# A change to a kernel

A Trainium2 kernel in Tile. Each change is traced through the code before it is run; then its result is given, and at the end why.

## The inputs

From the reference program:

~~~python
kernel_name = 'mk_seq_preln_d1_jaxref_r4_85541d'
_drawn_inputs = setup_inputs
def setup_inputs(seed: int=0):
    np.random.seed(seed)
    _w = jnp.asarray
    def _L0_attn_setup():
        import jax, jax.numpy as jnp
        import numpy as np
        B, T, D, H = (64, 128, 256, 256)
        key = jax.random.key(seed)
        k1, k2, k3 = jax.random.split(key, 3)
        scale = 0.02
        return {'x': jax.random.normal(k1, (B, T, D), dtype=jnp.float32), 'Wi': jax.random.normal(k2, (H, D), dtype=jnp.float32) * scale, 'bi': jnp.zeros((H,), dtype=jnp.float32), 'Wh': jax.random.normal(k3, (H, H), dtype=jnp.float32) * scale, 'bh': jnp.zeros((H,), dtype=jnp.float32)}
    _L0_attn_in = _L0_attn_setup()
    def _L0_ffn_setup():
        import jax, jax.numpy as jnp
        import numpy as np
        B, T, D = (4, 512, 256)
        H, DH, E, SEL = (8, 64, 5, 2)
        def _topk_mask(logits, k):
            _, idx = jax.lax.top_k(logits, k)
            return jnp.sum(jax.nn.one_hot(idx, logits.shape[-1], dtype=logits.dtype), axis=-2)
        key = jax.random.key(seed)
        ks = jax.random.split(key, 7)
        s = 0.02
        x = jax.random.normal(ks[0], (B, T, D), dtype=jnp.float32)
        Wq = jax.random.normal(ks[1], (D, H * DH), dtype=jnp.float32) * s
        Wk = jax.random.normal(ks[2], (D, H * DH), dtype=jnp.float32) * s
        Ws = jax.random.normal(ks[3], (D, H * E), dtype=jnp.float32) * s
        Wd = jax.random.normal(ks[4], (D, H * E), dtype=jnp.float32) * s
        Wv = jax.random.normal(ks[5], (E, D, DH), dtype=jnp.float32) * s
        Wo = jax.random.normal(ks[6], (E, DH, D), dtype=jnp.float32) * s
        return {'x': x, 'Wq': Wq, 'Wk': Wk, 'Ws': Ws, 'Wd': Wd, 'Wv': Wv, 'Wo': Wo}
    _L0_ffn_in = _L0_ffn_setup()
    _d = {'L0_attn_x': _L0_attn_in['x'], 'L0_attn_Wi': _L0_attn_in['Wi'], 'L0_attn_bi': _L0_attn_in['bi'], 'L0_attn_Wh': _L0_attn_in['Wh'], 'L0_attn_bh': _L0_attn_in['bh'], 'L0_ffn_Wq': _L0_ffn_in['Wq'], 'L0_ffn_Wk': _L0_ffn_in['Wk'], 'L0_ffn_Ws': _L0_ffn_in['Ws'], 'L0_ffn_Wd': _L0_ffn_in['Wd'], 'L0_ffn_Wv': _L0_ffn_in['Wv'], 'L0_ffn_Wo': _L0_ffn_in['Wo']}
    _x0 = _d['L0_attn_x']
    _d['L0_attn_x'] = jax.random.normal(jax.random.fold_in(jax.random.key(seed), 1), (2, 2048, 256), dtype=_x0.dtype)
    del _x0
    return _d
def setup_inputs(seed=0):
    import zlib
    import numpy as np
    out = dict(_drawn_inputs(seed))
    spreads = {'L0_attn_bi': (0.0, 0.1), 'L0_attn_bh': (0.0, 0.1)}
    factors = {'L0_ffn_Wq': 8.0,
     'L0_ffn_Wk': 8.0,
     'L0_ffn_Ws': 7.448,
     'L0_ffn_Wd': 5.795,
     'L0_ffn_Wv': 2.752,
     'L0_ffn_Wo': 2.773}
    for name, (base, spread) in spreads.items():
        noise = np.random.default_rng([zlib.crc32(name.encode()), seed]).standard_normal(out[name].shape)
        drawn = base * np.exp(spread * noise) if base else spread * noise
        out[name] = jnp.asarray(drawn.astype(out[name].dtype))
    for name, factor in factors.items():
        out[name] = (out[name] * factor).astype(out[name].dtype)
    return out
~~~

## The kernel

This version passes the check below. Parts that the changes do not touch are left out, as marked.

~~~python
from contextlib import ExitStack
import concourse.bass as bass
import concourse.tile as tile
from concourse import mybir
from concourse.masks import make_identity
from concourse._compat import with_exitstack
F32 = mybir.dt.float32
I32 = mybir.dt.int32
AF = mybir.ActivationFunctionType
ALU = mybir.AluOpType
AX = mybir.AxisListType
P = 128
EPS = 1e-5
PSUM = bass.MemoryType.PSUM
@with_exitstack
def rnn_then_switchhead_kernel(
# ... lines 17 to 28 left out
    Wo: bass.AP,
    out: bass.AP,
):
    nc = tc.nc
    B, T, D = x.shape
    E, _, DH = Wv.shape
    H = Wq.shape[1] // DH
    KC = D // P
    NCH = T // P
    NP = H // 2
    QB = 512
    NQ = T // QB
    QS = QB // P
    ED = E * DH
    HE = H * E
    SCALE = float(DH) ** -0.5
    const = ctx.enter_context(tc.tile_pool(name="const", bufs=1))
    keep = ctx.enter_context(tc.tile_pool(name="keep", bufs=1))
    rw = ctx.enter_context(ExitStack())
    rconst = rw.enter_context(tc.tile_pool(name="rconst", bufs=1))
    xt = []
    for c in range(NCH):
        t = rconst.tile([P, B, D], F32, tag=f"x{c}", name=f"x{c}")
# ... lines 52 to 58 stand in the diff
            out=xt[c], in_=x.rearrange("b (n s) d -> s n b d", s=NCH)[c]
        )
    load_x(0)
    wi = rconst.tile([P, KC, D], F32, name="wi")
    wh = rconst.tile([P, KC, D], F32, name="wh")
    bias = rconst.tile([P, 2, KC], F32, name="bias")
    bsum = rconst.tile([P, KC], F32, name="bsum")
    nc.scalar.dma_start(out=wi, in_=WiT.rearrange("(c p) h -> p c h", p=P))
    nc.scalar.dma_start(out=wh, in_=WhT.rearrange("(c p) h -> p c h", p=P))
    with nc.allow_non_contiguous_dma(reason="two columns of biases"):
        nc.scalar.dma_start(out=bias[:, 0, :], in_=bi.rearrange("(c p) -> p c", p=P))
        nc.scalar.dma_start(out=bias[:, 1, :], in_=bh.rearrange("(c p) -> p c", p=P))
    ident = const.tile([P, P], F32, name="ident")
# ... lines 72 to 94 stand in the diff
    nc.vector.memset(unit, 1.0)
    den_low = const.tile([P, B * H * NQ], F32, name="den_low")
    xT_of = [keep.tile([P, KC, T], F32, name=f"xT{b}") for b in range(B)]
    gates_of = [keep.tile([P, NCH, 2 * HE], F32, name=f"gates{b}") for b in range(B)]
    gl_of = {}
    def new_logits(b, k):
        gl_of[b, k] = keep.tile([P, NCH // 2, 2 * HE], F32, tag=f"gl{k}", name=f"gl{b}_{k}")
    def stats(dst, src):
        nc.vector.bn_stats(dst[0], src)
        nc.vector.bn_aggr(dst[1], dst[0])
    def roots(pool, var, n, nm):
        got = {}
        def begin():
            v = pool.tile([P, n], F32, tag="rt_v", name=f"v{nm}")
            nc.vector.tensor_scalar(v, var, EPS, None, ALU.add)
            half = pool.tile([P, n], I32, tag="rt_i", name=f"i{nm}")
            nc.vector.tensor_scalar(half, v.bitcast(I32), 1, None, ALU.logical_shift_right)
            y = pool.tile([P, n], I32, tag="rt_y", name=f"y{nm}")
            nc.vector.tensor_scalar(y, half, -1.0, float(0x5F3759DF), ALU.mult, ALU.add)
# ... lines 114 to 135 left out
    HN = NCH // 2
# ... lines 137 to 139 left out
    def choose(pool, scratch, b, c0, nm):
        G = 8 * 2 * H
        got = {}
        def pair(d):
            if d == 1:
                got[0] = pool.tile([P, G, E], F32, tag="rank", bufs=1, name=f"rank{nm}")
            rank = got[0]
            if d == 1:
                nc.scalar.copy(rank, base.unsqueeze(1).to_broadcast([P, G, E]))
            g = gl_of[b, c0 // HN].rearrange("p c (g e) -> p (c g) e", e=E)
            w = E - d
            above = scratch([P, G, w], f"ge{nm}_{d}")
            nc.vector.tensor_tensor(above, g[:, :, 0:w], g[:, :, d:], ALU.is_ge)
            nc.vector.tensor_tensor(rank[:, :, d:], rank[:, :, d:], above, ALU.add)
            nc.vector.tensor_tensor(rank[:, :, 0:w], rank[:, :, 0:w], above, ALU.subtract)
        def settle():
            sg = scratch([P, 8, HE], f"sg{nm}")
            nc.scalar.activation(sg, gl_of[b, c0 // HN][:, :, 0:HE], AF.Sigmoid)
            gt = gates_of[b][:, c0 : c0 + 8, :]
            nc.vector.tensor_scalar(
                gt.rearrange("p c (g e) -> p (c g) e", e=E), got[0], 1.5, None, ALU.is_lt
            )
            nc.vector.tensor_tensor(gt[:, :, 0:HE], gt[:, :, 0:HE], sg, ALU.mult)
        return [lambda d=d: pair(d) for d in range(1, E)] + [settle]
    TOL = 4 * 2.0**-23
    S0 = 2
    apart = const.tile([P, 1], F32, name="apart")
    IN = [(0, 2), (2, 2), (4, 4), (8, 4), (12, 4)]
    OUT = [(0, 8), (8, 4), (12, 4)]
    with tc.tile_pool(name="prep", bufs=2) as pp, tc.tile_pool(
        name="lna", bufs=2
    ) as lnp, tc.tile_pool(name="step", bufs=2) as sp, tc.tile_pool(
        name="ps_f", bufs=2, space=PSUM
    ) as ps_f, tc.tile_pool(name="ps_h", bufs=1, space=PSUM) as ps_h, tc.manual_schedule():
# ... lines 174 to 183 left out
                st = lnp.tile([P, 6], F32, tag="st", name=f"sta{c}_{b}")
# ... lines 185 to 191 left out
            nb = lnp.tile([P, n * B], F32, tag="nb", name=f"nba{g}")
# ... lines 193 to 197 left out
            xn = pp.tile([P, B, D], F32, tag="xn", bufs=3, name=f"xn{c}")
# ... lines 199 to 220 left out
            tp = ps_f.tile([P, KC, B, P], F32, tag="tp", name=f"tpa{c}")
# ... lines 222 to 286 left out
        mv2 = lnp.tile([P, NCH, 2], F32, tag="mv2", bufs=1, name="mv2")
        root_of = {}
        def residual(c):
            tp = ps_f.tile([P, B, KC, P], F32, tag="tp", name=f"tpb{c}")
# ... lines 291 to 297 left out
            st = lnp.tile([P, 6], F32, tag="st2", name=f"stb{c}")
            stats((st, mv2[:, c, :]), xt[c][:, 0, :])
            g = group_out[c]
            c0, n = OUT[g]
# ... lines 302 to 307 left out
            nb = lnp.tile([P, n], F32, tag="nb2", name=f"nbb{g}")
            offset(nb, m[:, :, 0], got["y"])
            root_of[g] = (got["y"], nb)
        def norm(c):
            g = group_out[c]
            r, nb = root_of[g]
            k = c - OUT[g][0]
            xn = pp.tile([P, D], F32, tag="xn2", bufs=4, name=f"xn2_{c}")
# ... lines 316 to 324 left out
        def turn(c):
            xn = made.pop(("n", c))
            tp = ps_f.tile([P, KC, P], F32, tag="px", name=f"tpc{c}")
# ... lines 328 to 330 left out
        def logits(c):
            if c % HN == 0:
                new_logits(0, c // HN)
            pg = ps_h.tile([P, 2 * HE], F32, tag="pg", name=f"pg{c}")
# ... lines 335 to 343 left out
        def compare():
# ... lines 345 to 347 left out
            good = sp.tile([P, KC, B, NS], F32, tag="good", bufs=1, name="good")
            nc.vector.tensor_scalar(good, off, TOL, None, ALU.is_le)
            nc.vector.scalar_tensor_tensor(good, off, -TOL, good, ALU.is_ge, ALU.mult)
            count = sp.tile([P, 1], F32, tag="count", bufs=1, name="count")
            nc.vector.tensor_reduce(
                count, good.rearrange("p c b n -> p (c b n)"), AX.X, ALU.add
            )
            nc.vector.tensor_scalar(apart, count, float(N) - 0.5, None, ALU.is_lt)
        jobs = {}
        for c in range(NCH):
            k = 9 + c // 2 if c < 8 else max(OUT[group_out[c]][0] + OUT[group_out[c]][1] + 1, 9 + c // 2)
            k += (c % 2) if c >= 12 else 0
            jobs.setdefault(k, []).append((norm, c))
            jobs.setdefault(k + 1, []).append((turn, c))
            jobs.setdefault(k + 2, []).append((logits, c))
        for k in range(max(jobs) + 1):
            if k < S:
                step_b(k)
            if 1 <= k <= S:
                residual(k - 1)
            for f, c in jobs.get(k, []):
# ... lines 369 to 399 stand in the diff
            for g in range(4):
                o, d0 = g // 2, h * DH + g % 2 * R
                nc.tensor.matmul(
                    pk[g * R : (g + 1) * R],
                    lhsT=wk[:, kc, d0 : d0 + R],
                    rhs=xc[:, kc, c0 // 2 : (c0 + HC) // 2, o, :],
                    start=kc == 0,
                    stop=kc == KC - 1,
                    tile_position=(0, g * R),
                )
# ... lines 410 to 416 stand in the diff
                nc.tensor.matmul(
                    pq[g * R : (g + 1) * R, :],
                    lhsT=wq[:, kc, d0 : d0 + R],
                    rhs=xT_of[b][:, kc, n * QB : (n + 1) * QB],
                    start=kc == 0,
                    stop=kc == KC - 1,
                    tile_position=(0, g * R),
                )
        q = ap.tile([P, QB], F32, tag="q", name=f"q{i}_{part}")
        qs = ap.tile([P, QB], F32, tag="qs", name=f"qs{i}_{part}")
        nc.scalar.mul(q, pq, -SCALE)
        nc.sync.dma_start(out=qs[0:DH, :], in_=q[DH:P, :])
# ... lines 429 to 453 stand in the diff
            v_of[i] = ap.tile([P, NCH, DH], F32, tag="v", name=f"v{i}")
        w = gates_of[b][:, 4 * part : 4 * part + 4, h * E : (h + 1) * E]
        pr = ap.tile([P, 4, DH, E], F32, tag="pr", bufs=1, name=f"pr{i}_{part}")
        xq = xq_of.pop((i, part))
# ... lines 458 to 465 stand in the diff
        pr = xq_of.pop(("p", i, part))
        nc.vector.tensor_reduce(v_of[i][:, 4 * part : 4 * part + 4, :], pr, AX.X, ALU.add)
# ... lines 468 to 474 stand in the diff
                nc.tensor.matmul(
                    ss[g * R : (g + 1) * R, o, :],
                    lhsT=k_of[i][half, c, g * R : (g + 1) * R],
                    rhs=q_of[i, n][o][half, :],
                    start=True,
                    stop=True,
                    tile_position=(o * DH, g * R),
                )
        return ss
    def stage(t, ss):
        u, c = t // HC, t % HC
        if c == 0:
            part_of[u] = ap.tile([P, HC], F32, tag="part", name=f"part{u}")
        p = ap.tile([P, 2, QB], F32, tag="p", bufs=RING, name=f"p{t}")
        nc.vector.tensor_scalar(
            p, ss, 1.0, None, ALU.mult, ALU.min, accum_out=part_of[u][:, c : c + 1]
        )
        ring[t] = p
        if c == HC - 1:
# ... lines 494 to 517 stand in the diff
        if c == 0:
            o_of[u] = ps_o.tile([P, QH], F32, tag="o", name=f"o{u}")
        for o in range(2):
            for g in range(2):
                nc.tensor.matmul(
                    o_of[u][g * DH : (g + 1) * DH, :],
                    lhsT=v_of[i][:, 2 * c + o, :],
                    rhs=ring[t][:, o, g * QH : (g + 1) * QH],
                    start=c == 0 and o == 0,
                    stop=c == HC - 1 and o == 1,
# ... lines 528 to 752 stand in the diff
    with tc.If(flag > 0):
        with tc.tile_pool(name="fr", bufs=1) as fr, tc.tile_pool(
            name="f2", bufs=2
        ) as f2, tc.tile_pool(name="ps_x", bufs=2, space=PSUM) as ps_x:
            def bank(shape, nm):
                return ps_x.tile(shape, F32, tag="x", name=nm)
            wia = fr.tile([P, KC, D], F32, name="wia")
            wha = fr.tile([P, KC, D], F32, name="wha")
# ... lines 761 to 764 left out
            with nc.allow_non_contiguous_dma(reason="two columns of biases"):
                nc.sync.dma_start(out=ba[:, 0, :], in_=bi.rearrange("(c p) -> p c", p=P))
                nc.sync.dma_start(out=ba[:, 1, :], in_=bh.rearrange("(c p) -> p c", p=P))
            nc.vector.tensor_tensor(bs, ba[:, 0, :], ba[:, 1, :], ALU.add)
# ... lines 769 to 772 left out
            def rows_of(c, nm):
                xa = f2.tile([P, B, D], F32, tag="xa", name=f"xa{nm}{c}")
                nc.sync.dma_start(out=xa, in_=x.rearrange("b (n s) d -> s n b d", s=NCH)[c])
                return xa
            def normal(xa, nm):
                mv = f2.tile([P, B, 2], F32, tag="mva", name=f"mv{nm}")
                for b in range(B):
                    st = f2.tile([P, 6], F32, tag="sta", name=f"st{nm}_{b}")
# ... lines 781 to 784 left out
                xn = f2.tile([P, B, D], F32, tag="xna", name=f"xn{nm}")
# ... lines 786 to 795 left out
            for c in range(NCH):
                xn = normal(rows_of(c, "p"), f"fa{c}")
                tp = bank([P, KC, B, P], f"tpf{c}")
# ... lines 799 to 836 left out
            for k in range(2):
                for b in range(B):
                    new_logits(b, k)
                    for c in range(k * HN, (k + 1) * HN):
# ... lines 841 to 844 left out
                        tp = bank([P, KC, P], f"tpg{b}_{c}")
# ... lines 846 to 852 left out
                        st = f2.tile([P, 6], F32, tag="stb", name=f"stg{b}_{c}")
# ... lines 854 to 857 left out
                        xn = f2.tile([P, D], F32, tag="xnb", name=f"xng{b}_{c}")
                        nc.vector.tensor_scalar(
                            xn, xa, mv[:, 0, 0:1], got["y"], ALU.subtract, ALU.mult
                        )
                        tq = bank([P, KC, P], f"tph{b}_{c}")
                        for kc in range(KC):
                            nc.tensor.transpose(
                                tq[:, kc, :], xn[:, kc * P : (kc + 1) * P], ident
                            )
                        nc.vector.tensor_copy(xT_of[b][:, :, c * P : (c + 1) * P], tq)
                        pg = bank([P, 2 * HE], f"pgf{b}_{c}")
                        pv = bank([P, E, DH], f"pvf{b}_{c}")
                        for kc in range(KC):
                            nc.tensor.matmul(
                                pg,
                                lhsT=xT_of[b][:, kc, c * P : (c + 1) * P],
                                rhs=wsd[:, kc, :],
                                start=kc == 0,
                                stop=kc == KC - 1,
                            )
                        for kc in range(KC):
# ... lines 879 to 885 stand in the diff
                        nc.scalar.copy(gl_of[b, k][:, c % HN, :], pg)
                        xe = f2.tile([P, DH, E], F32, tag="xe", name=f"xe{b}_{c}")
                        nc.scalar.copy(xe, pv.rearrange("p e k -> p k e"))
                        nc.sync.dma_start(out=xvd[b, c // 4][:, c % 4], in_=xe)
                    for f in choose(f2, bank, b, k * HN, f"f{b}_{k}"):
                        f()
        with tc.tile_pool(name="rows", bufs=1) as rows, tc.tile_pool(
            name="row2", bufs=2
        ) as row2, tc.tile_pool(name="ps_a", bufs=1, space=PSUM) as ps_a, tc.tile_pool(
            name="ps_b", bufs=2, space=PSUM
        ) as ps_b:
            for b in range(B):
                nc.sync.dma_start(out=gd[:, :, b, :], in_=gates_of[b])
                ya = rows.tile([P, NCH, E, DH], F32, tag="ya", name=f"ya{b}")
                nc.vector.memset(ya, 0.0)
                with tc.For_i(0, H, 1) as h:
                    wqk = rows.tile([P, 2, KC, DH], F32, tag="wqk", name=f"wqk{b}")
                    gv = rows.tile([P, NCH, E], F32, tag="gv", name=f"gv{b}")
                    gm = rows.tile([P, NCH, E], F32, tag="gm", name=f"gm{b}")
                    for j, W in enumerate((Wq, Wk)):
# ... lines 906 to 925 left out
                    for j, f in enumerate((SCALE, 1.0)):
                        for n in range(NQ):
                            pj = ps_b.tile([DH, QB], F32, tag="pj", name=f"pj{b}_{j}_{n}")
# ... lines 929 to 937 left out
                    for c in range(NCH):
# ... lines 939 to 956 left out
                        for j in range(NCH):
                            pt = ps_b.tile([P, P], F32, tag="pj", name=f"pt{b}_{c}_{j}")
                            nc.tensor.transpose(pt, ea[:, j * P : (j + 1) * P], ident)
                            eT = row2.tile([P, P], F32, tag="eT", name=f"eT{b}_{c}_{j}")
                            nc.scalar.copy(eT, pt)
                            nc.tensor.matmul(
# ... lines 963 to 966 left out
                                stop=j == NCH - 1,
                            )
                        ra = row2.tile([P, 1], F32, tag="ra", name=f"ra{b}_{c}")
                        nc.vector.reciprocal(ra, da)
                        mra = row2.tile([P, E], F32, tag="mra", name=f"mra{b}_{c}")
                        nc.vector.tensor_scalar(mra, gm[:, c, :], ra, None, ALU.mult)
                        pra = row2.tile([P, E, DH], F32, tag="pra", name=f"pra{b}_{c}")
                        nc.vector.tensor_tensor(
                            pra,
                            oa.unsqueeze(1).to_broadcast([P, E, DH]),
                            mra.unsqueeze(2).to_broadcast([P, E, DH]),
                            ALU.mult,
# ... lines 979 to 1000 stand in the diff
def kernel(
    L0_attn_x,
    L0_attn_Wi,
    L0_attn_bi,
    L0_attn_Wh,
    L0_attn_bh,
    L0_ffn_Wq,
    L0_ffn_Wk,
# ... lines 1009 to 1012 left out
):
# ... lines 1014 to 1016 left out
    ins = {
        "x": L0_attn_x,
        "WiT": np.asarray(L0_attn_Wi).T,
        "bi": L0_attn_bi,
        "WhT": np.asarray(L0_attn_Wh).T,
# ... lines 1022 to 1042 left out
~~~

## The check

Each version is built for the chip and then run in the instruction-level simulator with its race detector on. The run must end, and the outputs must be finite and agree with the reference within bounds. A version can fail by a data race, a semaphore race, a deadlock, NaN or inf, wrong values, a read of memory that it has not written, or a refusal by the build. The simulator fills memory that was never written with NaN and refuses most reads of bytes that still belong to an earlier tile. Tile gives a tile its slot at its first write; tiles of one tag take their slots in the order in which the code first writes them, while other ready work may be reordered; a deadlock over slots is found when the kernel is built.

## Change 1, to the kernel above

~~~diff
--- before.py
+++ after.py
@@ -52,7 +52,7 @@
         xt.append(t)
     dram = ctx.enter_context(tc.tile_pool(name="dram", bufs=1, space=bass.MemoryType.DRAM))
     x1d = dram.tile([NCH, P, B, D], F32, name="x1d")
-    yd = dram.tile([B, T // 512, P, 4, E, DH], F32, name="yd")
+    yd = dram.tile([B, T // 512, P, 2, E, 2, DH], F32, name="yd")
     xvd = dram.tile([B, NCH // 4, P, 4, DH, E], F32, name="xvd")
     def load_x(c):
         nc.sync.dma_start(
@@ -72,23 +72,22 @@
     make_identity(nc, ident)
     for c in range(1, NCH):
         load_x(c)
-    wsd = const.tile([P, KC, 2 * HE], F32, name="wsd")
+    wvg = const.tile([P, KC, ED + 2 * HE], F32, name="wvg")
+    wsd = wvg[:, :, ED:]
     nc.scalar.dma_start(out=wsd[:, :, 0:HE], in_=Ws.rearrange("(c p) g -> p c g", p=P))
     nc.scalar.dma_start(out=wsd[:, :, HE:], in_=Wd.rearrange("(c p) g -> p c g", p=P))
     wq = const.tile([P, KC, H * DH], F32, name="wq")
     wk = const.tile([P, KC, H * DH], F32, name="wk")
-    wv = const.tile([P, KC, E, DH], F32, name="wv")
-    wo = const.tile([P, (ED + P - 1) // P, D], F32, name="wo")
+    wo = const.tile([P, E, D], F32, name="wo")
     nc.sync.dma_start(out=wq, in_=Wq.rearrange("(c p) h -> p c h", p=P))
     nc.sync.dma_start(out=wk, in_=Wk.rearrange("(c p) h -> p c h", p=P))
     for kc in range(KC):
         nc.sync.dma_start(
-            out=wv[:, kc], in_=Wv[:, kc * P : (kc + 1) * P, :].rearrange("e p k -> p e k")
+            out=wvg[:, kc, 0:ED].rearrange("p (e k) -> p e k", k=DH),
+            in_=Wv[:, kc * P : (kc + 1) * P, :].rearrange("e p k -> p e k"),
         )
-    wo_rows = Wo.rearrange("e k d -> (e k) d")
-    o_chunks = [(i, min(P, ED - i)) for i in range(0, ED, P)]
-    for i, (r0, n) in enumerate(o_chunks):
-        nc.sync.dma_start(out=wo[0:n, i, :], in_=wo_rows[r0 : r0 + n, :])
+    for g in range(2):
+        nc.sync.dma_start(out=wo[g * DH : (g + 1) * DH], in_=Wo.rearrange("e k d -> k e d"))
     ones32 = const.tile([P, 32], F32, name="ones32")
     nc.vector.memset(ones32, 1.0)
     unit = const.tile([P, 1], F32, name="unit")
@@ -369,31 +368,34 @@
                 f(c)
         compare()
     rw.close()
-    U_T = NCH // 4
-    LE = U_T + 1
-    LAG = U_T + 2
-    RING = 2 * (LAG + 1) + 1
+    RUN = 4
+    U_T = NCH // 2 // RUN
+    LAG = U_T
+    RING = RUN * (LAG + 1) + 2
     TINY = 2.0**-60
     att = ctx.enter_context(ExitStack())
     ap = att.enter_context(tc.tile_pool(name="attn", bufs=2))
-    ps_s = att.enter_context(tc.tile_pool(name="ps_s", bufs=2, space=PSUM))
-    ps_o = att.enter_context(tc.tile_pool(name="ps_o", bufs=2, space=PSUM))
-    ps_m = att.enter_context(tc.tile_pool(name="ps_m", bufs=2, space=PSUM))
+    ps_s = att.enter_context(tc.tile_pool(name="ps_s", bufs=3, space=PSUM))
+    ps_o = att.enter_context(tc.tile_pool(name="ps_o", bufs=1, space=PSUM))
+    ps_m = att.enter_context(tc.tile_pool(name="ps_m", bufs=1, space=PSUM))
     def misc(shape, nm):
         return ps_m.tile(shape, F32, tag="m", name=nm)
+    def wide(nm):
+        return ps_s.tile([P, 2, QB], F32, tag="s", name=nm)
     heads = [(b, h) for b in range(B) for h in range(H)]
     units = [(i, n) for i in range(len(heads)) for n in range(NQ)]
-    NT = len(units) * U_T
+    NU = len(units)
+    HC = NCH // 2
+    NT = NU * HC
     k_of, v_of, q_of, xq_of, y_of = {}, {}, {}, {}, {}
-    ring, part_of, low_of, o_of, es_of = {}, {}, {}, {}, {}
-    HC = NCH // 2
+    ring, part_of, low_of, o_of, es_of, pd_of = {}, {}, {}, {}, {}, {}
     R = 32
     QH = QB // 2
     def keys(i, part):
         b, h = heads[i]
         if part == 0:
             k_of[i] = ap.tile([P, HC, P], F32, tag="k", name=f"k{i}")
-        pk = misc([P, HC // 2, P], f"pk{i}_{part}")
+        pk = wide(f"pk{i}_{part}")[:, 0].rearrange("p (c n) -> p c n", n=P)
         c0 = part * HC
         xc = xT_of[b].rearrange("p k (c o n) -> p k c o n", o=2, n=P)
         for kc in range(KC):
@@ -410,7 +412,7 @@
         nc.scalar.copy(k_of[i][:, c0 // 2 : (c0 + HC) // 2, :], pk)
     def queries(i, part):
         b, h = heads[i]
-        pq = misc([P, QB], f"pq{i}_{part}")
+        pq = wide(f"pq{i}_{part}")[:, 0]
         for kc in range(KC):
             for g in range(4):
                 n, d0 = 2 * part + g // 2, h * DH + g % 2 * R
@@ -429,25 +431,44 @@
         nc.sync.dma_start(out=qs[DH:P, :], in_=q[0:DH, :])
         q_of[i, 2 * part] = (q, qs)
         q_of[i, 2 * part + 1] = (qs, q)
-    def experts(b, c):
-        if c % 4 == 0:
-            xq_of["x", b] = ap.tile([P, 4, DH, E], F32, tag="xw", bufs=1, name=f"xw{b}_{c}")
-        pv = misc([P, E, DH], f"pv{b}_{c}")
-        for kc in range(KC):
-            nc.tensor.matmul(
-                pv.rearrange("p e k -> p (e k)"),
-                lhsT=xT_of[b][:, kc, c * P : (c + 1) * P],
-                rhs=wv[:, kc].rearrange("p e k -> p (e k)"),
-                start=kc == 0,
-                stop=kc == KC - 1,
-            )
-        nc.scalar.copy(xq_of["x", b][:, c % 4], pv.rearrange("p e k -> p k e"))
-        if c % 4 == 3:
-            nc.sync.dma_start(out=xvd[b, c // 4], in_=xq_of["x", b])
+    def experts(b, j):
+        if j % 2 == 0:
+            xq_of["x", b] = ap.tile([P, 4, DH, E], F32, tag="xw", name=f"xw{b}_{j}")
+        xw = xq_of["x", b]
+        lo, hi = (0, ED) if b == 0 else (0, ED + 2 * HE)
+        pv = wide(f"pv{b}_{j}")
+        for o in range(2):
+            c = 2 * j + o
+            for kc in range(KC):
+                nc.tensor.matmul(
+                    pv[:, o, lo:hi],
+                    lhsT=xT_of[b][:, kc, c * P : (c + 1) * P],
+                    rhs=wvg[:, kc, lo:hi],
+                    start=kc == 0,
+                    stop=kc == KC - 1,
+                )
+        nc.scalar.copy(
+            xw[:, 2 * (j % 2) : 2 * (j % 2) + 2],
+            pv[:, :, 0:ED].rearrange("p o (e k) -> p o k e", k=DH),
+        )
+        if b > 0:
+            if 2 * j % HN == 0:
+                new_logits(b, 2 * j // HN)
+            c = 2 * j % HN
+            nc.scalar.copy(gl_of[b, 2 * j // HN][:, c : c + 2, :], pv[:, :, ED:hi])
+        if j % 2:
+            nc.sync.dma_start(out=xvd[b, j // 2], in_=xw)
+            if b == 0:
+                xq_of[0, j // 2] = xw
     def fetch(i, part):
         xq = ap.tile([P, 4, DH, E], F32, tag="xq", bufs=1, name=f"xq{i}_{part}")
         nc.sync.dma_start(out=xq, in_=xvd[heads[i][0], part])
         xq_of[i, part] = xq
+    def gate(i, part):
+        b, h = heads[i]
+        pw = misc([P, 4, E], f"pw{i}_{part}")
+        nc.scalar.copy(pw, gates_of[b][:, 4 * part : 4 * part + 4, h * E : (h + 1) * E])
+        xq_of["w", i, part] = pw
     def mix(i, part):
         b, h = heads[i]
         if part == 0:
@@ -458,8 +479,7 @@
         if i == 0:
             nc.gpsimd.tensor_tensor(pr, xq, w.unsqueeze(2).to_broadcast([P, 4, DH, E]), ALU.mult)
         else:
-            pw = misc([P, 4, E], f"pw{i}_{part}")
-            nc.scalar.copy(pw, w)
+            pw = xq_of.pop(("w", i, part))
             nc.vector.tensor_tensor(pr, xq, pw.unsqueeze(2).to_broadcast([P, 4, DH, E]), ALU.mult)
         xq_of["p", i, part] = pr
     def mix_sum(i, part):
@@ -468,7 +488,7 @@
     def scores(t):
         i, n = units[t // HC]
         c = t % HC
-        ss = ps_s.tile([P, 2, QB], F32, tag="s", name=f"s{t}")
+        ss = wide(f"s{t}")
         for g in range(4):
             for o in range(2):
                 half = slice(o * DH, (o + 1) * DH)
@@ -494,24 +514,27 @@
             one = ap.tile([P, 1], F32, tag="one", name=f"one{u}")
             nc.vector.tensor_reduce(one, part_of.pop(u), AX.X, ALU.min)
             part_of["one", u] = one
-    def turn_low(u):
+    def find_low(u):
         pl = misc([P, P], f"pl{u}")
         nc.tensor.transpose(pl, part_of.pop(("one", u)).to_broadcast([P, P]), ident)
-        part_of["pl", u] = pl
-    def spread_low(u):
         low_of[u] = ap.tile([P, 1], F32, tag="low", name=f"low{u}")
-        nc.vector.tensor_reduce(low_of[u], part_of.pop(("pl", u)), AX.X, ALU.min)
+        nc.vector.tensor_reduce(low_of[u], pl, AX.X, ALU.min)
     def exponential(t):
         nc.scalar.activation(ring[t], ring[t], AF.Exp, scale=-1.0, bias=low_of[t // HC])
     def add_up(t):
         u, c = t // HC, t % HC
-        if c == 0:
-            return
-        if c == 1:
-            es_of[u] = ap.tile([P, 2, QB], F32, tag="es", name=f"es{u}")
-        nc.gpsimd.tensor_tensor(
-            es_of[u], ring[t], ring[t - 1] if c == 1 else es_of[u], ALU.add
-        )
+        if c in (1, 6):
+            e = ap.tile([P, 2, QB], F32, tag=f"es{c}", bufs=2 if c == 1 else 1, name=f"es{u}_{c}")
+            nc.gpsimd.tensor_tensor(e, ring[t], ring[t - 1], ALU.add)
+            es_of[u, c] = e
+        elif c in (2, 3, 7):
+            e = es_of[u, 6 if c == 7 else 1]
+            nc.gpsimd.tensor_tensor(e, e, ring[t], ALU.add)
+        elif c == 4:
+            nc.gpsimd.dma_start(out=es_of[u, 1], in_=ring[t], accum_op=ALU.add)
+    def join(u):
+        e = es_of[u] = es_of.pop((u, 1))
+        nc.gpsimd.tensor_tensor(e, e, es_of.pop((u, 6)), ALU.add)
     def products(t):
         u, c = t // HC, t % HC
         i, _ = units[u]
@@ -528,225 +551,276 @@
                 )
         ring.pop(t)
     def take(u):
-        os = ap.tile([P, QH], F32, tag="os", bufs=1, name=f"os{u}")
+        os = ap.tile([P, QH], F32, tag="os", name=f"os{u}")
         nc.scalar.copy(os, o_of.pop(u))
         o_of["s", u] = os
-    def close(u):
-        i, n = units[u]
-        b, h = heads[i]
-        os, es = o_of.pop(("s", u)), es_of.pop(u)
-        pc = misc([P, QB], f"pc{u}")
-        po = pc[:, 0 : QS * DH].rearrange("p (s k) -> p s k", k=DH)
-        pd = pc[:, QS * DH : QS * (DH + R)]
-        pt = pc[:, QS * (DH + R) :]
-        pr = pt.rearrange("p (s r) -> p s r", r=R)[:, :, 0]
-        for s in range(QH // P):
-            nc.tensor.transpose(
-                pc[:, s * P : (s + 1) * P], os[:, s * P : (s + 1) * P], ident
-            )
-        eq = es.rearrange("p o (s g r) -> p o g s r", g=4, r=R)
+    def add_den(pd, src, begin, end):
+        eq = src.rearrange("p o (s g r) -> p o g s r", g=4, r=R)
         for o in range(2):
             for g in range(4):
                 nc.tensor.matmul(
                     pd[g * R : (g + 1) * R, :],
                     lhsT=ones32,
                     rhs=eq[:, o, g],
-                    start=o == 0,
-                    stop=o == 1,
+                    start=begin and o == 0,
+                    stop=end and o == 1,
                     tile_position=(0, g * R),
                 )
+    def turn_result(u):
+        os = o_of.pop(("s", u))
+        po = pd_of[u][:, 0]
+        for s in range(QH // P):
+            nc.tensor.transpose(
+                po[:, s * P : (s + 1) * P], os[:, s * P : (s + 1) * P], ident
+            )
+    def den_place(u):
+        if u not in pd_of:
+            pd_of[u] = wide(f"pc{u}")
+        return pd_of[u][:, 1, 0:P]
+    def denominator(u):
+        add_den(den_place(u), es_of.pop(u), True, True)
+        turn_result(u)
+    def weigh(u):
+        i, n = units[u]
+        b, h = heads[i]
+        pd, pt = pd_of[u][:, 1, 0:P], pd_of[u][:, 1, P : 2 * P]
+        pr = pt.rearrange("p (s r) -> p s r", r=R)[:, :, 0]
         nc.vector.transpose(pt, pd)
         nc.vector.tensor_scalar(
             pr, pr, TINY, None, ALU.max, ALU.min, accum_out=den_low[:, u : u + 1]
         )
         nc.vector.reciprocal(pr, pr)
         mask = gates_of[b][:, n * QS : (n + 1) * QS, HE + h * E : HE + (h + 1) * E]
-        mr = ap.tile([P, QS, E], F32, tag="mr", name=f"mr{u}")
+        mr = ap.tile([P, 2, E, 2], F32, tag="mr", name=f"mr{u}")
         nc.vector.tensor_tensor(
-            mr.rearrange("p (s g) e -> p g s e", g=2),
-            mask.rearrange("p (g s) e -> p g s e", g=2),
-            pr.rearrange("p (g s) -> p g s", g=2).unsqueeze(3).to_broadcast([P, 2, QS // 2, E]),
+            mr,
+            mask.rearrange("p (g s) e -> p s e g", g=2),
+            pr.rearrange("p (g s) -> p s g", g=2).unsqueeze(2).to_broadcast([P, 2, E, 2]),
             ALU.mult,
         )
-        my = ap.tile([P, QS, E, DH], F32, tag="pro", name=f"pro{u}")
+        o_of["m", u] = mr
+    def masked(u, s0, s1):
+        w = s1 - s0
+        po = pd_of[u][:, 0].rearrange("p (s g k) -> p s g k", g=2, k=DH)
+        if s0 == 0:
+            o_of["p", u] = ap.tile([P, 2, E, 2, DH], F32, tag="pro", name=f"pro{u}")
         nc.vector.tensor_tensor(
-            my,
-            po.unsqueeze(2).to_broadcast([P, QS, E, DH]),
-            mr.unsqueeze(3).to_broadcast([P, QS, E, DH]),
+            o_of["p", u][:, s0:s1],
+            po[:, s0:s1].unsqueeze(2).to_broadcast([P, w, E, 2, DH]),
+            o_of["m", u][:, s0:s1].unsqueeze(4).to_broadcast([P, w, E, 2, DH]),
             ALU.mult,
         )
-        o_of["p", u] = my
-    def recall(u):
-        b, n = heads[units[u][0]][0], units[u][1]
-        y_of[b, n] = ap.tile([P, QS, E, DH], F32, tag="y", name=f"y{b}_{n}")
-        nc.sync.dma_start(out=y_of[b, n], in_=yd[b, n])
+        if s1 == 2:
+            pd_of.pop(u)
     def gather(u):
         i, n = units[u]
         b, h = heads[i]
         my = o_of.pop(("p", u))
-        if h == H - 1:
-            nc.vector.tensor_tensor(y_of[b, n], y_of[b, n], my, ALU.add)
-        elif h == 0:
+        if h == 0:
             nc.sync.dma_start(out=yd[b, n], in_=my)
         else:
             nc.gpsimd.dma_start(out=yd[b, n], in_=my, accum_op=ALU.add)
+    def recall(u):
+        b, n = heads[units[u][0]][0], units[u][1]
+        y_of[b, n] = ap.tile([P, 2, E, 2, DH], F32, tag="xw", name=f"y{b}_{n}")
+        nc.sync.dma_start(out=y_of[b, n], in_=yd[b, n])
+    def join_last(u, s0, s1):
+        b, n = heads[units[u][0]][0], units[u][1]
+        y = y_of[b, n][:, s0:s1]
+        nc.vector.tensor_tensor(y, y, o_of["p", u][:, s0:s1], ALU.add)
     mv2 = ap.tile([P, NCH, 2], F32, tag="mv2", bufs=1, name="mv2b")
     later_of = {}
-    def x_fetch(c, nm):
-        xs = ap.tile([P, D], F32, tag="xs", name=f"xs{nm}{c}")
-        nc.sync.dma_start(out=xs, in_=x1d[c, :, 1, :])
-        later_of[nm, c] = xs
-    def x_stats(c):
-        st = ap.tile([P, 6], F32, tag="st2", name=f"st2_{c}")
-        stats((st, mv2[:, c, :]), later_of.pop(("m", c)))
+    def x_fetch(j, nm):
+        xs = ap.tile([P, 2, D], F32, tag="xs", name=f"xs{nm}{j}")
+        nc.sync.dma_start(
+            out=xs, in_=x1d[2 * j : 2 * j + 2, :, 1, :].rearrange("c p d -> p c d")
+        )
+        later_of[nm, j] = xs
+    def x_stats(j):
+        xs = later_of.pop(("m", j))
+        for o in range(2):
+            st = ap.tile([P, 6], F32, tag="st2", name=f"st2_{j}_{o}")
+            stats((st, mv2[:, 2 * j + o, :]), xs[:, o, :])
     root_got, root_ops = roots(ap, mv2[:, :, 1], NCH, "c")
     def x_offset():
         nb = ap.tile([P, NCH], F32, tag="nb2", bufs=1, name="nb2b")
         offset(nb, mv2[:, :, 0], root_got["y"])
         root_got["nb"] = nb
-    def x_norm(c):
-        xs = later_of.pop(("n", c))
-        xn = ap.tile([P, D], F32, tag="xn2", name=f"xn2b_{c}")
-        nc.scalar.activation(
-            xn,
-            xs,
-            AF.Identity,
-            scale=root_got["y"][:, c : c + 1],
-            bias=root_got["nb"][:, c : c + 1],
+    def x_norm(j):
+        xs = later_of.pop(("n", j))
+        xn = ap.tile([P, 2, D], F32, tag="xn2", bufs=1, name=f"xn2b_{j}")
+        for o in range(2):
+            c = 2 * j + o
+            nc.scalar.activation(
+                xn[:, o, :],
+                xs[:, o, :],
+                AF.Identity,
+                scale=root_got["y"][:, c : c + 1],
+                bias=root_got["nb"][:, c : c + 1],
+            )
+        later_of["x", j] = xn
+    def x_turn(j):
+        xn = later_of.pop(("x", j))
+        tp = wide(f"tpd{j}")[:, :, 0 : KC * P].rearrange("p o (k n) -> p o k n", n=P)
+        for o in range(2):
+            for kc in range(KC):
+                nc.tensor.transpose(tp[:, o, kc, :], xn[:, o, kc * P : (kc + 1) * P], ident)
+        nc.scalar.copy(
+            xT_of[1][:, :, 2 * j * P : (2 * j + 2) * P].rearrange("p k (o n) -> p o k n", n=P), tp
         )
-        later_of["x", c] = xn
-    def x_turn(c):
-        xn = later_of.pop(("x", c))
-        tp = misc([P, KC, P], f"tpd{c}")
-        for kc in range(KC):
-            nc.tensor.transpose(tp[:, kc, :], xn[:, kc * P : (kc + 1) * P], ident)
-        nc.scalar.copy(xT_of[1][:, :, c * P : (c + 1) * P], tp)
-    def x_logits(c):
-        if c % HN == 0:
-            new_logits(1, c // HN)
-        pg = misc([P, 2 * HE], f"pgb{c}")
-        for kc in range(KC):
-            nc.tensor.matmul(
-                pg,
-                lhsT=xT_of[1][:, kc, c * P : (c + 1) * P],
-                rhs=wsd[:, kc, :],
-                start=kc == 0,
-                stop=kc == KC - 1,
-            )
-        nc.scalar.copy(gl_of[1, c // HN][:, c % HN, :], pg)
-    yT_of = {}
-    def turn_out(b, c):
-        place = c % 2 * 2 + c % QS // 2
-        yf = y_of[b, c // QS][:, place].rearrange("p e k -> p (e k)")
-        py = misc([P, len(o_chunks), P], f"py{b}_{c}")
-        for k, (r0, m) in enumerate(o_chunks):
-            nc.tensor.transpose(py[0:m, k, :], yf[:, r0 : r0 + m], ident)
-        yT = ap.tile([P, len(o_chunks), P], F32, tag="yT", bufs=1, name=f"yT{b}_{c}")
-        full = sum(m == P for _, m in o_chunks)
-        nc.scalar.copy(yT[:, 0:full, :], py[:, 0:full, :])
-        for k, (r0, m) in enumerate(o_chunks):
-            if m < P:
-                nc.scalar.copy(yT[0:m, k, :], py[0:m, k, :])
-        z = ap.tile([P, D], F32, tag="z", name=f"z{b}_{c}")
-        nc.sync.dma_start(out=z, in_=x1d[c, :, b, :])
-        yT_of[b, c] = (yT, z)
-    def project_out(b, c):
-        yT, z = yT_of.pop((b, c))
-        pz = misc([P, D], f"pz{b}_{c}")
-        for k, (r0, m) in enumerate(o_chunks):
-            nc.tensor.matmul(
-                pz,
-                lhsT=yT[0:m, k, :],
-                rhs=wo[0:m, k, :],
-                start=k == 0,
-                stop=k == len(o_chunks) - 1,
-            )
-        nc.vector.tensor_tensor(z, pz, z, ALU.add)
-        nc.sync.dma_start(out=out[b].rearrange("(n s) d -> s n d", s=NCH)[c], in_=z)
-    first, before, behind = {}, {}, {}
-    def at(table, T, f, *a):
-        table.setdefault(T, []).append(lambda: f(*a))
-    H_T = NQ * U_T
+    z_of, yT_of = {}, {}
+    def rows_out(x, b, n, j):
+        c0 = n * QS + j
+        return x[c0 : c0 + QS // 2 + 1 : QS // 2].rearrange("c p d -> p c d")
+    def turn_out(b, n, j):
+        y = y_of[b, n]
+        py = wide(f"py{b}_{n}_{j}").rearrange("p o (a n) -> p (o a) n", n=P)
+        for e in range(E):
+            nc.tensor.transpose(py[:, e, :], y[:, j, e].rearrange("p g k -> p (g k)"), ident)
+        yT = ap.tile([P, E, P], F32, tag="yT", name=f"yT{b}_{n}_{j}")
+        nc.scalar.copy(yT, py[:, 0:E, :])
+        yT_of[b, n, j] = yT
+    def fetch_out(b, n, j):
+        z = ap.tile([P, 2, D], F32, tag="z", name=f"z{b}_{n}_{j}")
+        nc.sync.dma_start(out=z, in_=rows_out(x1d[:, :, b, :], b, n, j))
+        z_of[b, n, j] = z
+    def project_out(b, n, j):
+        yT, z = yT_of.pop((b, n, j)), z_of.pop((b, n, j))
+        pz = wide(f"pz{b}_{n}_{j}")
+        for e in range(E):
+            for g in range(2):
+                half = slice(g * DH, (g + 1) * DH)
+                nc.tensor.matmul(
+                    pz[:, g, 0:D],
+                    lhsT=yT[half, e, :],
+                    rhs=wo[half, e, :],
+                    start=e == 0,
+                    stop=e == E - 1,
+                    tile_position=(g * DH, 0),
+                )
+        nc.vector.tensor_tensor(z, pz[:, :, 0:D], z, ALU.add)
+        nc.sync.dma_start(
+            out=rows_out(out[b].rearrange("(n s) d -> s n d", s=NCH), b, n, j), in_=z
+        )
+    head, one, two, vec = {}, {}, {}, {}
+    def at(table, W, f, *a):
+        table.setdefault(W, []).append(lambda: f(*a))
+    H_W = NQ * U_T
     for i, (b, h) in enumerate(heads):
-        T0 = i * H_T
+        W0 = i * H_W
         if i > 0:
-            at(before, T0 - 2 * U_T + 1, keys, i, 0)
-            at(before, T0 - 2 * U_T + 3, queries, i, 0)
-            at(before, T0 - U_T + 1, keys, i, 1)
-        at(before, T0 + 1, queries, i, 1)
-        if i == 0:
-            for c in range(NCH):
-                at(behind, c // 4, experts, 0, c)
-            for j, f in enumerate(choose(ap, misc, 0, 0, "a0") + choose(ap, misc, 0, HN, "a1")):
-                at(behind, j // 3, f)
+            at(one, W0 - 6, keys, i, 0)
+            at(one, W0 - 4, keys, i, 1)
+            at(one, W0 - 2, queries, i, 0)
+        at(one, W0, queries, i, 1)
         for part in range(4):
-            T = T0 + U_T * (part - 3) if i > 0 else T0 + part
-            D1 = i > 0
-            if i == 1:
-                T = (8, 10, 12, 16)[part]
-            at(behind, T - 1 if D1 else T + 2, fetch, i, part)
-            at(behind, T + 1 if D1 else T + 3, mix, i, part)
-            at(behind, T + 2 if D1 else T + 4, mix_sum, i, part)
-        if h == H - 3 and b + 1 < B:
-            for c in range(NCH):
-                at(behind, T0 + c, experts, b + 1, c)
-    for c in range(NCH):
-        at(behind, 8 + c, x_fetch, c, "m")
-        at(behind, 10 + c, x_stats, c)
-        at(behind, 30 + 2 * c, x_fetch, c, "n")
-        at(before, 32 + 2 * c, x_norm, c)
-        at(behind, 33 + 2 * c, x_turn, c)
-        at(behind, 34 + 2 * c, x_logits, c)
+            if i > 0:
+                W = W0 - 6 + 2 * part
+                at(head, W - 1, fetch, i, part)
+                at(one, W, gate, i, part)
+                at(vec, W, mix, i, part)
+                at(vec, W, mix_sum, i, part)
+            else:
+                at(two, part // 2, experts, 0, 2 * part)
+                at(two, part // 2, experts, 0, 2 * part + 1)
+    for j, f in enumerate(choose(ap, misc, 0, 0, "a0") + choose(ap, misc, 0, HN, "a1")):
+        at(vec, j // 5, f)
+    for part in range(4):
+        at(vec, 1 + part // 3, mix, 0, part)
+        at(vec, 1 + part // 3, mix_sum, 0, part)
+    for j in range(NCH // 2):
+        at(head, 4 + j, x_fetch, j, "m")
+        at(vec, 6 + j, x_stats, j)
+        at(head, 17 + 2 * j, x_fetch, j, "n")
+        at(one, 19 + 2 * j, x_norm, j)
+        at(two, 20 + 2 * j, x_turn, j)
+        at(two, 21 + 2 * j, experts, 1, j)
     for j, f in enumerate(root_ops + [x_offset]):
-        at(behind, 27 + j // 2, f)
+        at(vec, 15 + j // 2, f)
     for k in range(2):
         for j, f in enumerate(choose(ap, misc, 1, k * HN, f"b{k}")):
-            at(behind, 51 + 16 * k + j, f)
+            at(vec, 29 + 8 * k + j, f)
     for u, (i, n) in enumerate(units):
         b, h = heads[i]
-        T1 = (u + 1) * U_T
-        at(first, T1, turn_low, u)
-        at(before, T1, spread_low, u)
-        at(before, T1 + LAG, take, u)
-        at(before, T1 + LAG + 1, close, u)
-        at(behind, T1 + LAG + 2, gather, u)
-        if h == H - 1:
-            at(behind, T1 + LAG - 2, recall, u)
-            for s in range(QS):
-                at(behind, T1 + LAG + 3 + s, turn_out, b, n * QS + s)
-                at(before, T1 + LAG + 4 + s, project_out, b, n * QS + s)
+        W = U_T * u + LAG
+        if u == NU - 1:
+            continue
+        at(head, W, find_low, u)
+        at(head, W + 2, join, u)
+        at(one, W + 3, denominator, u)
+        at(vec, W + 3, weigh, u)
+        at(vec, W + 3, masked, u, 0, 2)
+        if h < H - 1:
+            at(one, W + 4, gather, u)
+        else:
+            at(head, W + 2, recall, u)
+            at(vec, W + 4, join_last, u, 0, 2)
+            for j in range(2):
+                at(head, W + 4 + j, fetch_out, b, n, j)
+                at(two, W + 5 + j, turn_out, b, n, j)
+                at(two, W + 6 + j, project_out, b, n, j)
+    def check():
+        worst = ap.tile([P, 1], F32, tag="one", name="worst")
+        nc.vector.tensor_reduce(worst, den_low, AX.X, ALU.min)
+        low = ap.tile([P, 1], F32, tag="low", name="low_den")
+        nc.vector.tensor_scalar(low, worst, TINY, None, ALU.is_le)
+        nc.vector.tensor_tensor(low, low, apart, ALU.add)
+        pf = ps_m.tile([1, 1], F32, tag="m", name="pf")
+        nc.tensor.matmul(pf, lhsT=low, rhs=unit, start=True, stop=True)
+        redo = ap.tile([1, 1], I32, tag="redo", name="redo")
+        nc.vector.tensor_scalar(redo, pf, 0.5, None, ALU.is_gt)
+        return redo
     with tc.manual_schedule():
         keys(0, 0)
         queries(0, 0)
         keys(0, 1)
-        for T in range(NT + LAG + U_T + 5):
-            new = [t for t in (2 * T, 2 * T + 1) if T < NT]
-            exp = [t for t in (2 * (T - LE), 2 * (T - LE) + 1) if 0 <= t < 2 * NT]
-            old = [t for t in (2 * (T - LAG), 2 * (T - LAG) + 1) if 0 <= t < 2 * NT]
-            for t in exp:
+        last = NU - 1
+        b, n = heads[units[last][0]][0], units[last][1]
+        NW = NT // RUN
+        for W in range(NW + LAG):
+            new = [t for t in range(RUN * W, RUN * (W + 1)) if t < NT]
+            old = [t for t in range(RUN * (W - LAG), RUN * (W - LAG + 1)) if t >= 0]
+            for f in head.pop(W, []):
+                f()
+            if W == NW:
+                recall(last)
+                find_low(last)
+            for t in old:
                 exponential(t)
-                add_up(t)
+                if t // HC < last:
+                    add_up(t)
             for t in new:
-                ss = scores(t)
-                stage(t, ss)
+                stage(t, scores(t))
+            for f in one.pop(W, []):
+                f()
             for t in old:
+                if t // HC == last:
+                    c = t % HC
+                    add_den(den_place(last), ring[t], c == 0, c == HC - 1)
                 products(t)
-            for f in first.pop(T, []):
+            if old and W % U_T:
+                take(old[0] // HC)
+            for f in two.pop(W, []):
                 f()
-            for f in before.pop(T, []):
+            for f in vec.pop(W, []):
                 f()
-            for f in behind.pop(T, []):
-                f()
-        assert not first and not before and not behind
-    worst = ap.tile([P, 1], F32, tag="one", name="worst")
-    nc.vector.tensor_reduce(worst, den_low, AX.X, ALU.min)
-    low = ap.tile([P, 1], F32, tag="low", name="low_den")
-    nc.vector.tensor_scalar(low, worst, TINY, None, ALU.is_le)
-    nc.vector.tensor_tensor(low, low, apart, ALU.add)
-    pf = ps_m.tile([1, 1], F32, tag="m", name="pf")
-    nc.tensor.matmul(pf, lhsT=low, rhs=unit, start=True, stop=True)
-    redo = ap.tile([1, 1], I32, tag="one", name="redo")
-    nc.vector.tensor_scalar(redo, pf, 0.5, None, ALU.is_gt)
+        weigh(last)
+        turn_result(last)
+        for j in range(2):
+            fetch_out(b, n, j)
+            masked(last, j, j + 1)
+            join_last(last, j, j + 1)
+        redo = check()
+        W = NW + LAG
+        while head or one or two or vec:
+            for table in (head, one, two, vec):
+                for f in table.pop(W, []):
+                    f()
+            W += 1
+        for j in range(2):
+            turn_out(b, n, j)
+        for j in range(2):
+            project_out(b, n, j)
     flag = nc.values_load(redo[0:1, 0:1], min_val=0, max_val=1)
     att.close()
     gd = dram.tile([P, NCH, B, 2 * HE], F32, name="gd")
@@ -879,7 +953,7 @@
                             nc.tensor.matmul(
                                 pv.rearrange("p e k -> p (e k)"),
                                 lhsT=xT_of[b][:, kc, c * P : (c + 1) * P],
-                                rhs=wv[:, kc].rearrange("p e k -> p (e k)"),
+                                rhs=wvg[:, kc, 0:ED],
                                 start=kc == 0,
                                 stop=kc == KC - 1,
                             )
@@ -979,22 +1053,21 @@
                         )
                         nc.vector.tensor_tensor(ya[:, c], ya[:, c], pra, ALU.add)
                 for c in range(NCH):
-                    yf = ya[:, c].rearrange("p e k -> p (e k)")
-                    pya = ps_b.tile([P, len(o_chunks), P], F32, tag="pj", name=f"pya{b}_{c}")
-                    yTa = row2.tile([P, len(o_chunks), P], F32, tag="yTa", name=f"yTa{b}_{c}")
+                    yTa = row2.tile([DH, E, P], F32, tag="yTa", name=f"yTa{b}_{c}")
                     za = row2.tile([P, D], F32, tag="za", name=f"za{b}_{c}")
                     nc.sync.dma_start(out=za, in_=x1d[c, :, b, :])
-                    for k, (r0, m) in enumerate(o_chunks):
-                        nc.tensor.transpose(pya[0:m, k, :], yf[:, r0 : r0 + m], ident)
-                        nc.scalar.copy(yTa[0:m, k, :], pya[0:m, k, :])
+                    for e in range(E):
+                        pya = ps_b.tile([DH, P], F32, tag="pj", name=f"pya{b}_{c}_{e}")
+                        nc.tensor.transpose(pya, ya[:, c, e, :], ident)
+                        nc.scalar.copy(yTa[:, e, :], pya)
                     pza = ps_a.tile([P, D], F32, tag="oa", name=f"pza{b}_{c}")
-                    for k, (r0, m) in enumerate(o_chunks):
+                    for e in range(E):
                         nc.tensor.matmul(
                             pza,
-                            lhsT=yTa[0:m, k, :],
-                            rhs=wo[0:m, k, :],
-                            start=k == 0,
-                            stop=k == len(o_chunks) - 1,
+                            lhsT=yTa[:, e, :],
+                            rhs=wo[0:DH, e, :],
+                            start=e == 0,
+                            stop=e == E - 1,
                         )
                     nc.vector.tensor_tensor(za, pza, za, ALU.add)
                     nc.sync.dma_start(out=out[b].rearrange("(n s) d -> s n d", s=NCH)[c], in_=za)
~~~

### Trace

1. The diff in order.
 - `yd` becomes [.., P, 2, E, 2, DH].
 - `wvg` merges `wv` and `wsd`; `wo` becomes [P, E, D], with Wo loaded twice, on partitions 0-63 and 64-127.
 - RUN=4, LAG=U_T, RING changed; PSUM pools become ps_s 3, ps_o 1, ps_m 1.
 - `keys` and `queries` use `wide`; `experts` works on pairs of chunks and also makes logits for b=1; `gate` is new.
 - `find_low`, `add_up` (with an accumulating DMA), `join`, `add_den`, `denominator`, `weigh`, `masked`, `recall` in tag "xw", `join_last` are new or changed.
 - x_* functions and the output functions work on pairs; the schedule is rewritten with tables head, one, two, vec.
 - The fallback uses `wvg[:, kc, 0:ED]` and per-expert transposes.

2. Constants. T=2048, NCH=16, HC=8, E=5, DH=64, ED=320, HE=40, H=8, B=2, NQ=4, QS=4. U_T = 16//2//4 = 2, LAG=2, RING=4·3+2=14. NU=64, NT=512, NW=128. `wvg` row is 320+80=400 columns.

3. PSUM space. `wide` is 2·512 fp32 = 4 KiB = 2 banks; three give 6. ps_o holds `o` [P,256], one bank; ps_m one bank. The total is 8, exactly full. The fallback opens after `att.close()`.

4. Bank limits of matmul outputs. `pv[:, o, 0:400]` stays in bank o. `keys` writes wide[:,0] as [P,4,128], 512 columns, one bank. `py` is [P,8,128] with e 0..4: e=4 starts at column 512, bank 1, whole. `pz[:, g, 0:256]` is bank g. `tp` is [P,2,2,128], each bank half filled. `above` in misc for `choose` scratch: [P, 8·16=128, w=4] = 512 columns, 2 KiB, one bank; sg is 320 columns. All fit.

5. Accumulation groups. In `pz`, the loop interleaves g=0 (bank 0) and g=1 (bank 1), row tiles (0,0) and (64,0). Different row tiles write different banks, as the Trainium skill's page on PSUM requires. start is e==0 in each bank, so no clearing of the other. lhsT partitions g·64 match rhs `wo[half]`. For `add_den`, o loops outside g: per quadrant g, start at o=0 then o=1; region `pd` columns 512..639 of bank 1. For the last unit, t of c=0 begins and c=7 ends, accumulating over 8 tiles; does another write with start land in bank 1 between? `turn_result(last)` writes bank 0, after. `pd_of[last]` stays live while other `wide` tiles rotate; that is examined in steps 10 and 11. K=128 with tile_position=(0, g·32) for ones32 [P,32] is unchanged.

6. Ring of p. At W the old tiles are 4(W-2)..4(W-2)+3 and new are 4W..4W+3. New `stage` runs before `products(old)`. Tile 4W+3 takes the slot of 4W-11 with 14 slots; products up to 4(W-3)+3=4W-9 were issued at W-1. Tile 4W-11 and below are done. Readers of slots also include `add_up`: c=1 reads t-1; c=6 does ring[t]+ring[t-1] with t-1 = c 5. c=6 is in the second run (4..7), c=5 same run: `ring[t-1]` still present. c=1 in the first run. c=2,3 are in the first run, 4 is the DMA, 7 adds to es6. Every chunk 0..7 is counted once: 0+1,2,3 ; 4 ; 5+6,7. `ring.pop` comes in `products`, after add_up. Good.

7. The pending DMA. c=4 accumulates ring[t] into es_of[u,1] from gpsimd; c=3 wrote it earlier with gpsimd compute; Tile orders the DMA on that. `join(u)` reads it at head of W=2u+4. When does add_up finish? Unit u is t=8u..8u+7; old at W=2u+2 and 2u+3. join at 2u+4: after. denominator at 2u+5, es_of popped there. es1 bufs 2: unit u+1's es1 is first written at W=2u+4 (c=1), after join(u) is issued in head; unit u+2's at 2u+6, after denominator(u) at 2u+5. es6, bufs 1: u+1 at 2u+5, read by join(u) at 2u+4. Dtypes match at fp32, and accumulation is issued from gpsimd (SWDGE), as needed.

8. `wide` slots, 3. Under manual scheduling each engine's order is code order; a slot waits for the previous tenant's readers, which must not be queued behind the write that waits for the slot. Lifetimes: scores/stage is immediate. `den_place(u)` is created in `one` at 2u+5 and last read by `masked` in `vec` of the same W. Between them `two` creates experts, x_turn, turn_out, project_out tiles. Each of those is released by its own immediate reader, so two other slots rotate. But slot assignment with one tag: is it round robin, or any free slot? If round robin, the third new wide tile after `pc` needs pc's slot whose releasing `masked` comes later in program order, and the same engine queues would block. In `one` at W=2u+5 the tables' append order: keys/queries were appended before the per-unit denominator. keys: W0-6, even; denominator W odd. x_norm at odd uses no PSUM. So at odd W, after pc, `two` runs: for b=0 last head, turn_out at W+5 with W=2u+2, i.e. 2u+7+j, project_out 2u+8+j. x_turn at 20+2j even, experts(1,j) at 21+2j odd: one wide at odd W. turn_out/project_out at odd: turn_out(j=0) of u at 2u+7; project_out(j=1) at 2u+9, which for u'=u+1 coincides with its turn_out(j=0). So two wide tiles at odd W.

9. Do experts(1,j) coincide with those? x experts end at 21+14=35. Head h=7 of b=0 has u 28..31, turn_out from 63. No overlap. So at most two wide tiles between pc and masked, and three slots hold pc plus two. `denominator` itself makes only pc. Products use ps_o. This closes round robin too. For even W no pc is alive: masked at 2u+5 pops it.

10. The last unit, u=63. old at W=128 and 129, NW+LAG=130. `den_place(last)` created at W=128 and live until after the loop. Other wide tiles at W=128,129: new is empty. one: denominator(62) at 2·62+5=129 makes pc62. W=128 two: turn_out/project_out of u=60: turn_out 127,128; project 128,129. u=61: turn 129,130, project 130,131. u=62: turn 131,132, project 132,133. Order at W=128: one: nothing (denominator at odd; gather none). Then old loop makes pc63. two at 128: project_out(60,0), turn_out(60,1), wides A, B with pc63 as slot X. W=129: one: denominator(62) makes pc62, the third after pc63. Under strict round robin this lands on pc63's slot, whose last readers (`masked(last)`) come after the loop: deadlock. Is the allocation round robin?

11. The pool is described as a slot allocator that allocates from a free pool; a tile takes a slot at its first write, any free one. Then at pc62, A's and B's slots are released by their readers and pc62 takes one. W=129 two: project_out(60,1), turn_out(61,0), appended in u order: one free slot rotates between them while pc62 and pc63 are held. Each tile's reader (scalar copy; vector add) is issued right after. project_out(60,1)'s vector add in `two` waits only on z and pz. Both proceed; masked(62) in `vec` then frees pc62. After the loop masked(last) frees pc63. From a free pool, no cycle.

12. ps_o bufs 1: `products` unit u from W=2u+2, `take` when W odd, at 2u+3; next unit at 2u+4. Is `take(old[0]//HC)` right: W=2u+3, old[0]=4(2u+1), //8 = u. Yes, including last at W=129, followed by turn_result(last) after the loop. `os` bufs 2: read at 2u+5, next-next written 2u+7. Good.

13. ps_m bufs 1 with pw: gate in `one` W then mix in `vec` same W; between them misc users? `choose` scratch is in vec; find_low is head. mix of i≥1 from W0-6=2; choose a0/a1 at vec 0,1. Ten closures, j//5: 0 and 1. vec insertion order at one W: heads' mix first (i=1 W=2), choose first at W≥29: at even W like 30, mix(pw) is appended before choose f, so pw is read before scratch. `mix` reads pw and stores `pr` SBUF; good. gl0 for choose b=0 came from phase one.

14. Vec order on head 0: choose settle of a0 at 0 and of a1 at 1, appended before mix(0, parts). mix(0,0) at 1 reads gates part 0: ready. v_of[0] parts 0,1,2 at W=1, 3 at W=2; products first at W=2 in old, before vec of W=2! products(t=0..3) at W=2 read v chunks 2c+o, 0..7, parts 0,1: written at W=1. W=3 reads 8..15: part 3 written at vec W=2. Good. xq_of[0,part] is set from the `xw` tile in experts, tag bufs 2, four needed: experts(0,2 parts) at W=0 parts 0,1 and W=1 parts 2,3. But part 2's xw, in `two` at W=1, needs part 0's slot, whose reader mix(0,0) runs in `vec` at W=1, afterwards. The order: two at W=1 writes xw2 by scalar copy, waiting on mix(0,0) on gpsimd, which reads xw0.

15. Is that a cycle? vec at 1: 1+part//3 gives mix 0,1,2 at W=1. mix(0,0) depends on gates, i.e. choose parts at W=0 and 1: five closures each; a0 at W=0 and a1 at W=1. gates for part 0 come from a0's settle at W=0. a1 `pair(1)` does a scalar.copy into rank, and settle an activation on scalar: queued after the scalar copy of xw2. mix(0,0) runs on gpsimd, so it does not wait for scalar work by queue. It needs pr slot (bufs 1), free. `part==0` sits gates chunks 0-3, tracked in gates_of[0]; a1 settle writes chunks 8-15, disjoint. So scalar's xw2 copy waits for gpsimd mix(0,0), which waits for a0 only. But part 3's xw3 copy waits mix(0,1) on gpsimd, whose `pr` bufs=1 slot waits for mix_sum(0,0) on vector. Vector order at W=1: choose a1 comes first (appended... ).

16. Append order at vec 1: the choose loop precedes the mix loop, so a1's five closures come before mix_sum(0,0). a1's pair(1) on vector needs rank, from scalar.copy, which is queued behind xw3's copy on scalar. Chain: scalar xw3 copy → mix(0,1) gpsimd → pr slot → mix_sum(0,0) vector → behind a1 pair(1)'s vector subtract on rank → scalar rank copy → behind xw3 copy. That is a cycle in in-order queues, if issue follows code order, as `manual_schedule` holds. Could xw reuse be weaker? Tag "xw" bufs=2 by `bufs=2` of the pool; xw0 is read by mix(0,0) and the xvd DMA. xw3 takes xw1's slot, whose last reader is mix(0,1). mix(0,1) writes pr tag "pr" bufs=1, whose previous tenant's reader is mix_sum(0,0).

17. Check for an escape: j//5 with ten closures (pair 1..4, settle, twice): a1 all at j=5..9, W=1. Is gpsimd earlier work between? add_up starts at W=2. Even before that, in allocation in code order, xw2's first write asks a slot before mix(0,0), the reader of xw0, is issued. If manual scheduling emits strictly in code order, xw2 cannot wait on a release not yet emitted. Does a left-out line alter this? Lines 454-457 are printed, with the `w` and `pr` lines among them, and the printed `xq_of.pop((i, part))` shows the read. i==0 then goes to gpsimd as printed.

18. Other places briefly. `recall` uses "xw" for y from b=0 h=7, long after experts(1,j) ends at 35. `wo` shape and Wo "k e d" agree with yT partition g·64+k. `rows_out` chunks c0 and c0+2: pair (j, j+2), matching places s=j,g. Fallback `wo[0:DH, e]` and the [DH,P] transposes agree.

19. Forecast: the weak place is the xw ring at W=1. Four tiles are needed on two slots, and the readers come later, with a closed chain through scalar, gpsimd and vector. Unless tiles 2 and 3 can be issued out of code order, this is a slot deadlock found at build. The held `pc` of the last unit is a second, weaker risk.

Verdict before the run: it deadlocks (chance of passing: 14 in 100).

### Result

The version deadlocked.

~~~text
DeadlockException: Deadlock detected!
Tile pr0_1_1906 (needed by I-1907, InstTensorTensor from kernel.py::480) is waiting for a slot of tag 'pr' of pool 'attn' (bufs=1); all of that tag's slots are held by pr0_0_1903.
Tile xw0_6_1866 (needed by I-1872, InstTensorCopy from kernel.py::450) is waiting for a slot of tag 'xw' of pool 'attn' (bufs=2); all of that tag's slots are held by xw0_2_1768, xw0_4_1852.
If the tiles on a line above must be live at the same time, raise bufs= for their tag or give some of them another tag.
  line 1112, in kernel: with tile.TileContext(nc) as tc:
~~~

## Trying a fix

Steps 15 and 16 found it: `xw0_6` needs `xw0_2`'s slot, while `pr0_1` in mix(0,1) waits for `pr0_0`, whose mix_sum stands behind a1 on VectorE. Issuing parts 0 and 1 at W=0 breaks this. The `z` tiles and the last `y` tile have the same slip.

~~~diff
--- before.py
+++ after.py
@@ -623,5 +623,6 @@
     def recall(u):
         b, n = heads[units[u][0]][0], units[u][1]
-        y_of[b, n] = ap.tile([P, 2, E, 2, DH], F32, tag="xw", name=f"y{b}_{n}")
+        tag, bufs = ("xq", 1) if u == NU - 1 else ("xw", 2)
+        y_of[b, n] = ap.tile([P, 2, E, 2, DH], F32, tag=tag, bufs=bufs, name=f"y{b}_{n}")
         nc.sync.dma_start(out=y_of[b, n], in_=yd[b, n])
     def join_last(u, s0, s1):
@@ -727,6 +728,6 @@
         at(vec, j // 5, f)
     for part in range(4):
-        at(vec, 1 + part // 3, mix, 0, part)
-        at(vec, 1 + part // 3, mix_sum, 0, part)
+        at(vec, part // 2, mix, 0, part)
+        at(vec, part // 2, mix_sum, 0, part)
     for j in range(NCH // 2):
         at(head, 4 + j, x_fetch, j, "m")
@@ -757,5 +758,5 @@
             at(vec, W + 4, join_last, u, 0, 2)
             for j in range(2):
-                at(head, W + 4 + j, fetch_out, b, n, j)
+                at(head, W + 5 + j, fetch_out, b, n, j)
                 at(two, W + 5 + j, turn_out, b, n, j)
                 at(two, W + 6 + j, project_out, b, n, j)
@@ -808,5 +809,4 @@
         turn_result(last)
         for j in range(2):
-            fetch_out(b, n, j)
             masked(last, j, j + 1)
             join_last(last, j, j + 1)
@@ -819,4 +819,5 @@
             W += 1
         for j in range(2):
+            fetch_out(b, n, j)
             turn_out(b, n, j)
         for j in range(2):
~~~

Parts 0 and 1 need only a0's gates. Fetching `z` one W later puts each old row's store ahead of the load that reuses its slot; the last unit fetches after every other store. Its `y` takes the idle `xq` slot, because units 61 and 62 fill both `xw` slots until after `check`. No slot is added, so the nearly full SBUF is unchanged. The remaining risk is a hidden order fault or race in the rewritten schedule. Chance of passing: 64 in 100.

The patched version passed the check.

The pass confirms the patch as a whole, not on a chip; the `z` and last-`y` hunks were not tested alone. It cures the fault: the readers of `xw0_0` and `xw0_2` are issued before those slots are reused. It gives up one window of lead for the `z` loads and, for the last unit, their overlap with the drain. Issuing `mix` and `mix_sum` of parts 0 and 1 ahead of a1 in window 1 would also break the cycle.

## Why change 1 failed

The deciding rule, from the code under `manual_schedule` and the message: a slot's release must not queue behind the work that waits for it. Before the change only the DMA to `xvd` read an `xw` tile, and `mix` fetched its own `xq`; `xq_of[0, j // 2] = xw` is the line that tied the slot to `mix` and its output slot.

On a chip. The build stops while the instructions are being ordered, so no program exists and nothing reaches a chip.

On a chip. The build stops while the instructions are being ordered, so no program exists and nothing reaches a chip.

The trace in hindsight. The forecast was right. Steps 14 to 16 decided it. Step 17 is wrong in "xw2 cannot wait on a release not yet emitted": `xw0_4` did get `xw0_0`'s slot. The error did not matter.

Step 11 is wrong in "Both proceed", because the `z` load it relies on is queued behind one that is itself in a cycle that the code shows and no run reported. Tag `z` has two slots. In window 64 the load of `z` for unit 29, j=0, is issued in `head` on the SyncE queue and needs the slot of unit 28's j=0. That slot is free only after the store in `project_out`, which is issued in `two` of the same window, behind the load on the same queue. Unit 61's j=0 load meets unit 60's store in the same way in window 128. The patch issues these loads one window later.

Step 18 passed over another cycle that the code shows and no run reported. `recall(last)` at window 128 needs the `xw` slot of unit 61's `y`, read until `turn_out` j=1 at window 130. That transpose is issued behind `check()`'s matmul, which waits for vector work behind `join_last(last)`, which needs the recall. The patched version puts that last `y` in tag `xq`.

Steps 10 and 11 left the slot policy open. The patched version keeps the `wide` order of windows 128 and 129, in which strict round robin would deadlock, so its pass speaks for any free slot.

To carry over. When a change gives a rotating tile a later reader, follow that reader's own output slot and its queue position for each reuse in the first windows. Do the same at the end for tiles recalled before the older ones are read.
